# A change to a kernel

A Trainium2 kernel in raw Bass. Each change is traced through the code before it is run; then its result is given, and at the end why.

## The inputs

The reference program's inputs, by name, type and shape:

~~~text
x: float32 [4, 512, 128]
ctx_1024: float32 [4, 77, 128]
mask_BxSxS2_ff1: float32 [4, 512, 77]
mask_BxS2_bf0: bool [4, 77]
mask_BxS2_bf1: bool [4, 77]
g_xattn: float32 [4]
g_ffn: float32 [4]
L0_xattn_Wq: float32 [128, 128]
L0_xattn_bq: float32 [128]
L0_xattn_Wk: float32 [128, 128]
L0_xattn_bk: float32 [128]
L0_xattn_Wv: float32 [128, 128]
L0_xattn_bv: float32 [128]
L0_ffn_W_fc: float32 [512, 128]
L0_ffn_ln_w: float32 [512]
L0_ffn_ln_b: float32 [512]
L0_ffn_W_proj: float32 [128, 512]
L1_xattn_Wq: float32 [128, 128]
L1_xattn_bq: float32 [128]
L1_xattn_Wk: float32 [128, 128]
L1_xattn_bk: float32 [128]
L1_xattn_Wv: float32 [128, 128]
L1_xattn_bv: float32 [128]
L1_xattn_Wo: float32 [128, 128]
L1_xattn_bo: float32 [128]
L1_xattn_logit_scale: float32 [16]
L1_xattn_bias_table: float32 [257, 16]
L1_ffn_gate_w: float32 [128, 64]
L1_ffn_gate_b: float32 [64]
L1_ffn_w1: float32 [64, 128, 512]
L1_ffn_b1: float32 [64, 512]
L1_ffn_w2: float32 [64, 512, 128]
L1_ffn_b2: float32 [64, 128]
L2_xattn_ln_x_g: float32 [128]
L2_xattn_ln_x_b: float32 [128]
L2_xattn_ln_l_g: float32 [128]
L2_xattn_ln_l_b: float32 [128]
L2_xattn_qn_g: float32 [64]
L2_xattn_kn_g: float32 [64]
L2_xattn_Wq: float32 [128, 1024]
L2_xattn_Wkv: float32 [128, 2048]
L2_xattn_Wout: float32 [1024, 128]
L2_xattn_bout: float32 [128]
L2_ffn_router_w: float32 [128, 8]
L2_ffn_w1: float32 [8, 128, 352]
L2_ffn_v1: float32 [8, 128, 352]
L2_ffn_w2: float32 [8, 352, 128]
L2_ffn_bias: float32 [128]
L3_xattn_Wq: float32 [128, 128]
L3_xattn_Wk: float32 [128, 128]
L3_xattn_Wv: float32 [128, 128]
L3_xattn_Wo: float32 [128, 128]
L3_xattn_q_norm_w: float32 [8]
L3_xattn_k_norm_w: float32 [8]
L3_ffn_Wg: float32 [16, 128]
L3_ffn_We_gate: float32 [16, 64, 128]
L3_ffn_We_up: float32 [16, 64, 128]
L3_ffn_We_down: float32 [16, 128, 64]
L3_ffn_Ws_gate: float32 [256, 128]
L3_ffn_Ws_up: float32 [256, 128]
L3_ffn_Ws_down: float32 [128, 256]
L3_ffn_Wsg: float32 [1, 128]
~~~

## The kernel

This version passes the check below. Parts that the changes do not touch are left out, as marked.

~~~python
from contextlib import ExitStack, contextmanager
import concourse.bass as bass
import numpy as np
from concourse import mybir
F32 = mybir.dt.float32
BF16 = mybir.dt.bfloat16
I32 = mybir.dt.int32
U32 = mybir.dt.uint32
ALU = mybir.AluOpType
ACT = mybir.ActivationFunctionType
AX = mybir.AxisListType
B, S, D = 4, 512, 128
T = B * S
P = 128
# ... lines 15 to 17 left out
H, DH = 16, 8
QUAD, HQ = 4, 4
ROWS = HQ * SK
CH = 3
CR = -(-ROWS // CH)
NEG = -131072.0
LN_EPS = 1e-5
# ... lines 25 to 32 left out
    def sem(self, name):
        if self.phases:
            self.phases[-1].append(self.nc.alloc_semaphore(name))
            return self.phases[-1][-1]
        return self.ctx.enter_context(self.nc.semaphore(name))
# ... lines 38 to 47 left out
    c.xT = c.keep("xT", [P, T])
    c.xn = c.keep("xn", [P, T])
    c.center = c.keep("center", [P, P])
    c.mean = c.keep("mean", [P, P])
# ... lines 52 to 61 left out
    c.gates = c.keep("gates", [P, 8])
    loaded, got, x_in = c.sem("shared_loaded"), c.sem("shared_cast"), c.sem("x_loaded")
# ... lines 64 to 77 left out
        def _(act):
            act.wait_ge(loaded, 12 * 16)
            nc.scalar.activation(c.gates[:, :], c.gates[:, :], ACT.Tanh).then_inc(got, 1)
        @block.vector
        def _(dve):
            dve.wait_ge(loaded, 12 * 16)
            nc.vector.tensor_copy(c.identb[:, :], c.ident[:, :]).then_inc(got, 1)
            nc.vector.tensor_copy(c.sel[:, :], c.self[:, :]).then_inc(got, 1)
            nc.vector.memset(c.onesb[:, :], 1.0).then_inc(got, 1)
            nc.vector.tensor_reduce(c.quadmask[:, :], c.headmask[:, :].rearrange("p (g h) -> p h g", g=QUAD),
                                    AX.X, ALU.add).then_inc(got, 1)
            dve.wait_ge(got, 5)
def layer_norm(c, name, pieces, loads=None, scratch=None, eps=LN_EPS):
# ... lines 91 to 93 left out
    with ExitStack() as ctx, c.phase():
        cen = ctx.enter_context(nc.psum_tensor(name + "_cen", [P, 4, 512], F32))
        var = ctx.enter_context(nc.psum_tensor(name + "_var", [P, 4, 512], F32))
        if scratch is None:
            scratch = ctx.enter_context(nc.sbuf_tensor(name + "_scratch", [P, 6, 512], F32))
        sq, lnv, rstd = scratch[:, 0:2, :], scratch[:, 2:4, :], scratch[:, 4:6, :]
        centred, squared, var_ready, logged, rstd_ready, normed, shifted = (
            c.sem(f"{name}_{s}") for s in ("centred", "squared", "var_ready", "logged", "rstd_ready", "normed", "shifted"))
# ... lines 102 to 104 left out
                def _(sp):
                    loads(sp)
            @block.tensor
            def _(pe):
                def variance(i):
                    w = pieces[i][2]
                    pe.wait_ge(squared, i + 1)
                    nc.tensor.matmul(var[:, i % 4, :w], c.mean[:, :], sq[:, i % 2, :w],
                                     start=True, stop=True).then_inc(var_ready, 1)
# ... lines 114 to 162 left out
def norm_x(c, name, loads=None, scratch=None):
    layer_norm(c, name, [(c.xT[:, s:s + S], c.xn[:, s:s + S], S) for s in range(0, T, S)], loads, scratch)
# ... lines 165 to 169 left out
        self.loaded = c.sem("f0_loaded")
    def load(self, sp):
        for dst, src in ((self.fc, "F0_W1"), (self.proj, "F0_W2"), (self.ln, "F0_ln")):
# ... lines 173 to 182 left out
        def ps(n, shape):
            return ctx.enter_context(nc.psum_tensor(f"{name}_{n}", shape, F32))
        def sem(n):
            return c.sem(f"{name}_{n}")
# ... lines 187 to 190 left out
        sq, lnv, rstd = (sb(n, [P, 2, S]) for n in ("sq", "lnv", "rstd"))
        h, hs = sb("h", [P, RING, S]), sb("hs", [P, RING, S])
        hp, hq, hsum = sb("hp", [P, S]), sb("hq", [P, S]), sb("hsum", [P, 2, S])
        sp_, sq_, ssum = sb("sp", [P, S]), sb("sqq", [P, S]), sb("ssum", [P, 2, S])
# ... lines 195 to 199 left out
        (centred, squared, var_ready, logged, rstd_ready, normed) = (
            sem(n) for n in ("centred", "squared", "var_ready", "logged", "rstd_ready", "normed"))
# ... lines 202 to 314 left out
                def normal(b):
                    dve.wait_ge(rstd_ready, b + 1)
                    nc.vector.tensor_tensor(c.xn[:, tokens(b)], CY[:, b, :], rstd[:, b % 2, :],
                                            ALU.mult).then_inc(normed, 1)
                def variance(b):
                    dve.wait_ge(mu_sq, b + 1)
                    nc.vector.scalar_tensor_tensor(out=v[:, b, :], in0=MM[:, 1, :], scalar=1.0 / NJ, in1=mu2[:, :],
                                                   op0=ALU.mult, op1=ALU.subtract).then_inc(var_made, 1)
# ... lines 323 to 410 left out
class Router:
    def __init__(self, c, ctx, name, E, weight, bias=None):
        self.c, self.name, self.E, self.weight, self.bias = c, name, E, weight, bias
        self.w = ctx.enter_context(c.nc.sbuf_tensor(name + "_w", [P, E], F32))
        self.bb = ctx.enter_context(c.nc.sbuf_tensor(name + "_bb", [P, E], F32))
        self.loaded = c.sem(name + "_loaded")
# ... lines 417 to 421 left out
    nc, name, E, w, bb, loaded = c.nc, router.name, router.E, router.w, router.bb, router.loaded
# ... lines 423 to 432 left out
        nload = 32 if router.bias else 16
# ... lines 434 to 437 left out
            def _(pe):
                pe.wait_ge(loaded, nload)
                for t in range(TILES):
                    mm = nc.tensor.matmul(L[:, t * E:(t + 1) * E], c.xn[:, t * P:(t + 1) * P], w[:, :],
                                          start=True, stop=True)
                mm.then_inc(logits, 1)
            @block.scalar
            def _(act):
                if softmax:
                    nc.scalar.preload_act_table_set(LOG_EXP)
                    act.wait_ge(made, 2)
                    nc.scalar.activation(e[:, :, :], s[:, :, :], ACT.Exp).then_inc(exped, 1)
# ... lines 450 to 508 left out
def sorted_glu_moe(c, name, gate):
    nc, d = c.nc, c.dram
    E, F, FP, K, NJ = 8, 352, 384, 2, 3
    NT = T * K // P + E - 1
    NTP = 40
    FETCH, SEND, AHEAD = 8, 4, 6
    with ExitStack() as whole, c.phase():
        def sem(n):
            return c.sem(f"{name}_{n}")
# ... lines 518 to 526 left out
            bias = sb("bias", [P, 2])
            src, dest = sb("src", [P, NTP], U32), sb("dest", [P, NTP], U32)
# ... lines 529 to 572 left out
                    sem(n) for n in ("centred", "squared", "var_ready", "logged", "rstd_ready", "normed"))
# ... lines 574 to 592 left out
                        def variance(b):
                            pe.wait_ge(squared, b + 1)
                            if b >= 2:
                                pe.wait_ge(logged, b - 1)
                            nc.tensor.matmul(VAR[:, b % 2, :], c.mean[:, :], sq[:, b % 2, :], start=True,
                                             stop=True).then_inc(var_ready, 1)
# ... lines 599 to 643 left out
                        def square(b):
                            act.wait_ge(centred, b + 1)
                            if b >= 2:
                                act.wait_ge(var_ready, b - 1)
                            nc.scalar.activation(sq[:, b % 2, :], CEN[:, b, :], ACT.Square).then_inc(squared, 1)
# ... lines 649 to 684 left out
                        def normal(b):
                            dve.wait_ge(rstd_ready, b + 1)
                            nc.vector.tensor_tensor(c.xn[:, tokens(b)], CEN[:, b, :], rstd[:, b % 2, :],
                                                    ALU.mult).then_inc(normed, 1)
# ... lines 689 to 849 left out
                def _(sp):
                    gather(sp, 0)
# ... lines 852 to 1017 left out
        self.gate, self.up, self.down = (sb(n, [P, 10, P]) for n in ("Wg", "Wu", "Wd"))
        self.router, self.shared = sb("Wr", [P, 16]), sb("wsg", [P, P])
        self.pair = sb("pair", [48, 8, P])
        self.loaded = c.sem("f3_loaded")
    def load(self, sp):
        d = self.c.dram
        for dst, src in ((self.gate[:, :, :], "F3_Wg"), (self.up[:, :, :], "F3_Wu"), (self.down[:, :, :], "F3_Wd"),
                         (self.router[:, :], "F3_router"), (self.shared[:, :], "F3_Wsg")):
# ... lines 1026 to 1036 left out
        def ps(n, shape):
            return ctx.enter_context(nc.psum_tensor(f"{name}_{n}", shape, F32))
        def sem(n):
            return c.sem(f"{name}_{n}")
        Wg, Wu, Wd, wr, wsg, pair = (weights.gate, weights.up, weights.down, weights.router, weights.shared,
                                     weights.pair)
        sq, lnv, rstd = (sb(n, [P, 2, S]) for n in ("sq", "lnv", "rstd"))
# ... lines 1044 to 1046 left out
        dif, th, wk = sb("dif", [P, QT]), sb("th", [P, QT]), sb("wk", [P, 2, QT])
# ... lines 1048 to 1056 left out
        (centred, squared, var_ready, logged, rstd_ready, normed, pair_made) = (
            sem(n) for n in ("centred", "squared", "var_ready", "logged", "rstd_ready", "normed", "pair_made"))
# ... lines 1059 to 1070 left out
            def _(sp):
                for b in range(B):
                    sp.wait_ge(x_updated, b + 1)
                    sp.dma_start(out[:, tokens(b)], c.xT[:, tokens(b)]).then_inc(stored, 16)
                sp.wait_ge(stored, 16 * B)
            @block.tensor
            def _(pe):
                def variance(b):
                    pe.wait_ge(squared, b + 1)
                    if b >= 2:
                        pe.wait_ge(logged, b - 1)
                    nc.tensor.matmul(BP[:, b % 2, :], c.mean[:, :], sq[:, b % 2, :], start=True,
                                     stop=True).then_inc(var_ready, 1)
# ... lines 1084 to 1192 left out
                def normal(b):
                    dve.wait_ge(rstd_ready, b + 1)
                    nc.vector.tensor_tensor(c.xn[:, tokens(b)], GU[:, b, :], rstd[:, b % 2, :],
                                            ALU.mult).then_inc(normed, 1)
# ... lines 1197 to 1295 left out
class ExpertRing:
    EARLY, ROUTED, SLOTS = 8, 12, 16
    PAIRS = 32
    def __init__(self, c, ctx):
        self.slots = [self.buffers(c, ctx, i) for i in range(self.EARLY)]
        self.loaded = [c.sem(f"ring_loaded{i}") for i in range(self.SLOTS)]
# ... lines 1302 to 1309 left out
        for dst, src in zip(self.slots[slot], (self.w1_dram, self.w2_dram)):
# ... lines 1311 to 1324 left out
def capacity_moe(c, name, gate, ring):
    nc, d = c.nc, c.dram
    E, K, CAP = 64, 3, 64
    PAIRS = ring.PAIRS
    FETCH, SEND, AHEAD = 8, 4, 6
    with ExitStack() as whole, c.phase():
        def sem(n):
            return c.sem(f"{name}_{n}")
# ... lines 1333 to 1340 left out
            src, dest = sb("src", [P, PAIRS], U32), sb("dest", [P, PAIRS], U32)
# ... lines 1342 to 1373 left out
                    sem(n) for n in ("centred", "squared", "var_ready", "logged", "rstd_ready", "normed"))
# ... lines 1375 to 1396 left out
                        def variance(b):
                            pe.wait_ge(squared, b + 1)
                            if b >= 2:
                                pe.wait_ge(logged, b - 1)
                            nc.tensor.matmul(VAR[:, b % 2, :], c.mean[:, :], sq[:, b % 2, :], start=True,
                                             stop=True).then_inc(var_ready, 1)
# ... lines 1403 to 1463 left out
                        def square(b):
                            act.wait_ge(centred, b + 1)
                            if b >= 2:
                                act.wait_ge(var_ready, b - 1)
                            nc.scalar.activation(sq[:, b % 2, :], CEN[:, b, :], ACT.Square).then_inc(squared, 1)
# ... lines 1469 to 1505 left out
                        def normal(b):
                            dve.wait_ge(rstd_ready, b + 1)
                            nc.vector.tensor_tensor(c.xn[:, tokens(b)], CEN[:, b, :], rstd[:, b % 2, :],
                                                    ALU.mult).then_inc(normed, 1)
# ... lines 1510 to 1656 left out
                def _(sp):
                    for n in range(ring.ROUTED, ring.SLOTS):
                        ring.load(sp, n)
                    for n in range(ring.SLOTS, PAIRS):
                        sp.wait_ge(y_ready, n - ring.SLOTS + 1)
                        ring.load(sp, n)
                    for i in range(SEND):
                        sp.wait_ge(rows_out[i], 16 * (PAIRS // SEND))
                    gather(sp, 0)
# ... lines 1666 to 1804 left out
def latent_attention(c, name, gate):
    nc, d = c.nc, c.dram
    NP, HD, NK = 8, 64, 5
    R = B * NP
    with ExitStack() as ctx, c.phase():
        def sb(n, shape, dt=F32):
            return ctx.enter_context(nc.sbuf_tensor(f"{name}_{n}", shape, dt))
        def ps(n, shape):
            return ctx.enter_context(nc.psum_tensor(f"{name}_{n}", shape, F32))
        def sem(n):
            return c.sem(f"{name}_{n}")
        cn = sb("cn", [P, B * SK])
        Wq, Wk, Wv = (sb(n, [P, NP * P]) for n in ("Wq", "Wk", "Wv"))
        Wo = sb("Wo", [P, NP, P])
        vec = sb("vec", [P, 8])
        cv = sb("cv", [P, 2])
        blk = sb("blk", [P, P])
        ones64 = sb("ones64", [P, HD])
        keym = sb("keym", [P, B * SK], I32)
        negQ = sb("negQ", [P, B, SK], BF16)
        rowm = sb("rowm", [P, B], I32)
# ... lines 1826 to 1831 left out
        sq, clip, lnn, rn = (sb(n, [P, 2, S]) for n in ("sq", "clip", "lnn", "rn"))
# ... lines 1833 to 1836 left out
        prob = sb("prob", [P, 2 * NK, S])
        acc = sb("acc", [P, 2, S])
        lnd, rden = sb("lnd", [P, S]), sb("rden", [P, S])
        on = sb("on", [P, NP, S])
        loaded, vec_in, prep = sem("loaded"), sem("vec_in"), sem("prep")
        loads = [(Wq[:, :], "A2_Wq"), (Wk[:, :], "A2_Wk"), (Wv[:, :], "A2_Wv"), (Wo[:, :, :], "A2_Wo"),
                 (blk[:, :], "blk64"), (rowm[0:SK, :], "rowmask2")]
        nload = 16 * (len(loads) + 1)
        def start_loads(sp):
            sp.dma_start(vec[:, :], d["A2_vec"]).then_inc(vec_in, 16)
            for dst, src in loads:
                sp.dma_start(dst, d[src]).then_inc(loaded, 16)
            sp.dma_start(keym[:, :], d["keymask2"].partition_broadcast(P)).then_inc(loaded, 16)
# ... lines 1850 to 1854 left out
        TP, SP = ps("TP", [P, 2, S]), ps("SP", [P, 2, S])
        MS = ps("MS", [P, 2, S])
        DEN, O = MS[:, 0, :], MS[:, 1, :]
        QP, KP = (ps(n, [P, S]) for n in ("QP", "KP"))
# ... lines 1859 to 1892 left out
        with nc.Block() as block:
# ... lines 1894 to 2087 left out
                def rms(g):
                    act.wait_ge(ms_clipped, g + 1)
                    nc.scalar.activation(lnn[:, :, :], clip[:, :, :], ACT.Ln).then_inc(ms_log, 1)
                    act.wait_ge(ms_log, g + 1)
                    if g:
                        act.wait_ge(q_normed, g)
                        act.wait_ge(k_normed, g)
                    nc.scalar.activation(rn[:, :, :], lnn[:, :, :], ACT.Exp, scale=-0.5).then_inc(ms_rms, 1)
# ... lines 2096 to 2157 left out
            def _(dve):
# ... lines 2159 to 2192 left out
                def reduce(g, u):
# ... lines 2194 to 2318 left out
def quad_attention(c, name, gate, wq, wk, wv, bq=None, bk=None, bv=None, wo=None, bo=None,
                   mask=False, relbias=False, rope=False, more_loads=None):
    nc, d = c.nc, c.dram
    with ExitStack() as ctx, c.phase():
        def sb(n, shape, dt=F32):
            return ctx.enter_context(nc.sbuf_tensor(f"{name}_{n}", shape, dt))
        def ps(n, shape):
            return ctx.enter_context(nc.psum_tensor(f"{name}_{n}", shape, F32))
        def sem(n):
            return c.sem(f"{name}_{n}")
        adds = mask or relbias
        Wq, Wk, Wv = sb("Wq", [P, P]), sb("Wk", [P, P]), sb("Wv", [P, P])
        vec = sb("vec", [P, 8])
        cv = sb("cv", [P, 6])
        kT = sb("kT", [P, B * SK])
# ... lines 2334 to 2336 left out
        qT = sb("qT", [P, T])
        qb = sb("qb", [P, T], BF16)
        nm = sb("nm", [P, QT, P], BF16)
        negm = sb("negm", [P, 2, S], BF16)
        prob = sb("prob", [P, 8, 512])
        lnd, rden, osb, on, up = (sb(n, [P, S]) for n in ("lnd", "rden", "osb", "on", "up"))
# ... lines 2343 to 2346 left out
        if mask:
            maskT = sb("maskT", [P, B * CH, S])
            maskQ = sb("maskQ", [P, B * QT, SK])
            maskQb = sb("maskQb", [P, B * QT, SK], BF16)
        if relbias:
            biasT = sb("biasT", [P, QUAD * CH, S])
            biasQ = sb("biasQ", [P, 3, QUAD * ROWS])
            biasQb = sb("biasQb", [P, 3, QUAD * ROWS], BF16)
            keym = sb("keym", [P, B * SK], I32)
            negQ = sb("negQ", [P, B, SK], BF16)
            keep = sb("keep", [P, B * SK])
            rowm = sb("rowm", [P, B * CH], I32)
            rowkeep = sb("rowkeep", [P, B, 2 * CH])
        if rope:
            Wqp, Wkp = sb("Wqp", [P, P]), sb("Wkp", [P, P])
            blk8 = sb("blk8", [P, P])
# ... lines 2363 to 2394 stand in the diff
            "q_added", "q_made", "q_cast", "v_ready", "v_made", "consts", "exp_scale", "kb_made", "masked", "k_step",
            "k_spread", "tall_made"))
        (s_ready, s_used, nm_turned, negm_ready, t_ready, t_added, p_ready, pv_done, den_log, den_ready, o_copied,
         o_normed, y_ready, up_ready, x_updated) = (sem(n) for n in (
            "s_ready", "s_used", "nm_turned", "negm_ready", "t_ready", "t_added", "p_ready", "pv_done", "den_log",
            "den_ready", "o_copied", "o_normed", "y_ready", "up_ready", "x_updated"))
        NU = 2 * QT
        N = B * CH
        UNITS = ((0, 1, 2), (3, 4, 5), (6, 7))
        KV = B * SK
# ... lines 2405 to 2428 stand in the diff
                                             start=True, stop=False)
                        if relbias:
                            nc.tensor.matmul(out, c.identb[:, :], biasQb[:, min(t, 2), g * ROWS:(g + 1) * ROWS],
# ... lines 2432 to 2438 stand in the diff
                                             start=False, stop=False)
                        mm = nc.tensor.matmul(out, qb[quarter(g), b * S + t * P:b * S + (t + 1) * P],
                                              kexpb[quarter(g), b, :], start=not adds, stop=True)
                    mm.then_inc(s_ready, 1)
                def turn(b):
                    pe.wait_ge(s_used, (b + 1) * NU)
# ... lines 2445 to 2460 left out
                def values(n):
# ... lines 2462 to 2470 left out
                    for g in range(QUAD):
                        mm = nc.tensor.matmul(DEN[quarter(g), :], c.rowmask[0:r, i, :],
                                              prob[0:r, 4 * (n % 2) + g, :], start=i == 0, stop=i == CH - 1)
                    mm.then_inc(pv_done, 1)
                def output(b):
# ... lines 2476 to 2507 stand in the diff
                                              start=True, stop=True)
# ... lines 2509 to 2541 stand in the diff
                    scores(n)
                    if wo and i == 1 and b:
# ... lines 2544 to 2556 left out
            def _(act):
# ... lines 2558 to 2569 left out
                def denominators(b):
# ... lines 2571 to 2575 left out
                    nc.scalar.activation(rden[:, :], lnd[:, :], ACT.Exp, scale=-1.0).then_inc(den_ready, 1)
                    if b < B - 1:
                        nc.scalar.copy(osb[:, :], O[:, :]).then_inc(o_copied, 1)
                def raise_by(b):
                    act.wait_ge(y_ready if wo else o_normed, b + 1)
                    if b:
# ... lines 2582 to 2626 stand in the diff
                for n in range(N):
                    b, i = divmod(n, CH)
                    exponential(n, 0)
# ... lines 2630 to 2637 left out
            def _(dve):
                def reduce(b, u):
                    t, half = u // 2, u % 2
                    dve.wait_ge(s_ready, b * NU + u + 1)
                    if b and u == 0:
# ... lines 2643 to 2649 stand in the diff
                    nc.vector.tensor_copy(negm[:, b % 2, :], turned).then_inc(negm_ready, 1)
                def add(n, j):
                    if not adds:
# ... lines 2653 to 2655 left out
                    dve.wait_ge(t_ready, QUAD * n + g + 2)
# ... lines 2657 to 2662 left out
                    else:
                        nc.vector.scalar_tensor_tensor(
                            out=added[0:r, g:g + 2, :],
# ... lines 2666 to 2672 stand in the diff
                    nc.vector.tensor_scalar(cv[:, 0:1], cv[:, 3:4], 4.0, DH ** -0.5, ALU.min,
                                            ALU.mult).then_inc(consts, 1)
                else:
# ... lines 2676 to 2690 stand in the diff
                                            None, ALU.mult).then_inc(masked, 1)
                    nc.vector.tensor_scalar(rowkeep[0:CR, :, 0:CH], rows, -1.0, 1.0, ALU.mult,
                                            ALU.add).then_inc(masked, 1)
                    nc.vector.tensor_scalar(rowkeep[0:CR, :, CH:], rows, NEG, None, ALU.mult).then_inc(masked, 1)
                    nc.vector.tensor_scalar(keep[:, :], keym[:, :], -1.0, 1.0, ALU.mult, ALU.add).then_inc(k_step, 1)
                    dve.wait_ge(k_step, 1)
                    dve.wait_ge(k_made, 1)
                    nc.vector.tensor_tensor(kT[:, :], kT[:, :], keep[:, :], ALU.mult).then_inc(k_step, 1)
                    dve.wait_ge(k_step, 2)
# ... lines 2700 to 2715 stand in the diff
                nc.vector.tensor_tensor(
                    kexp[:, :, :].rearrange("p b (h k) -> p b h k", h=HQ),
                    kT[:, :].rearrange("p (b a k) -> p b a k", b=B, a=1).broadcast_to([P, B, HQ, SK]),
                    c.quadmask[:, :].rearrange("p (b h k) -> p b h k", b=1, k=1).broadcast_to([P, B, HQ, SK]),
                    ALU.mult).then_inc(k_spread, 1)
# ... lines 2721 to 2731 stand in the diff
                    dve.wait_ge(q_added, b + 1)
                    dve.wait_ge(q_rms, b + 1)
                    nc.vector.tensor_tensor(qT[:, b * S:(b + 1) * S], ra[:, i, :], rr[:, i, :],
                                            ALU.mult).then_inc(q_made, 1)
                def cast(b):
                    dve.wait_ge(q_made, b + 1)
                    nc.vector.tensor_copy(qb[:, b * S:(b + 1) * S], qT[:, b * S:(b + 1) * S]).then_inc(q_cast, 1)
                def spread_values(b):
                    dve.wait_ge(v_ready, b + 1)
                    for i, j in ((0, 2), (2, 3)):
                        r, n = rows_of(i), j - i
                        nc.vector.tensor_tensor(
                            vexp[0:r, b, i * P:j * P].rearrange("p (i g e) -> p i g e", i=n, g=QUAD),
# ... lines 2745 to 2765 stand in the diff
                for n in range(N):
                    b, i = divmod(n, CH)
                    units = UNITS[i] if b + 1 < B else ()
                    if mask and i == 0:
# ... lines 2770 to 2780 left out
                nc.vector.tensor_tensor(on[:, :], O[:, :], rden[:, :], ALU.mult).then_inc(o_normed, 1)
                dve.wait_ge(up_ready, B)
                nc.vector.tensor_tensor(c.xT[:, T - S:], c.xT[:, T - S:], up[:, :], ALU.add).then_inc(x_updated, 1)
                dve.wait_ge(x_updated, B)
# ... lines 2785 to 2793 stand in the diff
                        pool.wait_ge(tall_made, b)
                        rows = maskT[0:CR, b * CH:(b + 1) * CH, :]
                        nc.gpsimd.tensor_scalar(rows, rows, 1e4, -1e4, ALU.mult, ALU.add).then_inc(tall_made, 1)
                for b in range(B - 1):
# ... lines 2798 to 2801 left out
                    tokens = c.xT[:, b * S:(b + 1) * S]
                    nc.gpsimd.tensor_tensor(tokens, tokens, up[:, :], ALU.add).then_inc(x_updated, 1)
def flamingo_kernel(nc, dram, out):
    with ExitStack() as ctx:
        c = Core(nc, ctx, dram)
        load_shared(c)
        with ExitStack() as until_moe:
            ring = ExpertRing(c, until_moe)
            ternary = TernaryWeights(c, until_moe)
            quad_attention(c, "a0", 0, "L0_Wq", "L0_Wk", "L0_Wv", bq=True, bk=True, bv=True, mask=True,
                           more_loads=first_loads(c, ring, ternary))
            ternary_ffn(c, "f0", 4, ternary)
            quad_attention(c, "a1", 1, "L1_Wq", "L1_Wk", "L1_Wv", bq=True, bk=True, bv=True, wo="L1_Wo", bo=True,
                           relbias=True)
# ... lines 2816 to 2821 left out
def shape_constants():
# ... lines 2823 to 2836 left out
    def rope(n, theta):
        freqs = f(theta) ** (-np.arange(0, DH, 2, dtype=f) / f(DH))
        ang = np.arange(n, dtype=f)[:, None] * freqs[None]
        half = d % DH % (DH // 2)
# ... lines 2841 to 2844 left out
    k["kcs"] = np.stack([np.tile(kc[:, ::-1], (1, B)), np.tile(ks[:, ::-1], (1, B))], 1)
# ... lines 2846 to 2852 left out
def layout(i):
# ... lines 2854 to 2858 left out
    o["gates"] = np.tile(np.concatenate([a["g_xattn"], a["g_ffn"]])[None], (P, 1))
# ... lines 2860 to 2866 left out
    half = DH // 2
# ... lines 2868 to 2881 left out
    mt[:, :ROWS] = np.tile(m.transpose(0, 2, 1), (1, HQ, 1))
# ... lines 2883 to 2891 left out
    rk[:, :ROWS] = np.tile(km, (1, HQ))
# ... lines 2893 to 2895 left out
    bias = a["L1_xattn_bias_table"][rel].transpose(2, 1, 0)
# ... lines 2897 to 2948 left out
~~~

## The check

Each version is built for the chip and then run in the instruction-level simulator with its race detector on. The run must end, and the outputs must be finite and agree with the reference within bounds. A version can fail by a data race, a semaphore race, a deadlock, NaN or inf, wrong values, a read of memory that it has not written, or a refusal by the build. The simulator fills memory that was never written with NaN and refuses most reads of bytes that still belong to an earlier tile.

## Change 1, to the kernel above

~~~diff
--- before.py
+++ after.py
@@ -2363,32 +2363,39 @@
             qcs = sb("qcs", [P, 2, S])
             kcs = sb("kcs", [P, 2, B * SK])
             rsq, rln, rr, ra, rb = (sb(n, [P, 2, S]) for n in ("rsq", "rln", "rr", "ra", "rb"))
-        loaded, tall_in, bq_loaded, bq_cast = sem("loaded"), sem("tall_in"), sem("bq_loaded"), sem("bq_cast")
-        loads = [(Wq[:, :], d[wq]), (Wk[:, :], d[wk]), (Wv[:, :], d[wv]), (vec[:, :], d[name + "_vec"])]
+        k_in, loaded, tall_in, bq_cast = sem("k_in"), sem("loaded"), sem("tall_in"), sem("bq_cast")
+        bq_loaded = [sem(f"bq_loaded{i}") for i in range(3)]
+        first = [(Wk[:, :], d[wk]), (vec[:, :], d[name + "_vec"])]
+        loads = [(Wq[:, :], d[wq]), (Wv[:, :], d[wv])]
         if wo:
             loads.append((Wo[:, :], d[wo]))
         if mask:
             loads.append((maskQ[:, :, :], d["maskQ"]))
         if relbias:
-            loads += [(keym[:, :], d["keymask"].partition_broadcast(P)), (rowm[0:CR, :], d["rowkeymask"])]
+            first += [(keym[:, :], d["keymask"].partition_broadcast(P)), (rowm[0:CR, :], d["rowkeymask"])]
         if rope:
-            loads += [(Wqp[:, :], d[wq + "_p"]), (Wkp[:, :], d[wk + "_p"]), (blk8[:, :], d["blk8"]),
-                      (qcs[:, :, :], d["qcs"]), (kcs[:, :, :], d["kcs"])]
-        nload = 16 * len(loads)
+            first += [(Wkp[:, :], d[wk + "_p"]), (blk8[:, :], d["blk8"]), (kcs[:, :, :], d["kcs"])]
+            loads += [(Wqp[:, :], d[wq + "_p"]), (qcs[:, :, :], d["qcs"])]
+        nfirst, nload = 16 * len(first), 16 * len(loads)
         EVEN = CR - CR % 16
         def start_loads(sp):
-            if relbias:
-                sp.dma_start(biasQ[:, :, :], d["biasQ"]).then_inc(bq_loaded, 16)
+            for dst, src in first:
+                sp.dma_start(dst, src).then_inc(k_in, 16)
             for dst, src in loads:
                 sp.dma_start(dst, src).then_inc(loaded, 16)
+            if relbias:
+                for i in range(3):
+                    sp.dma_start(biasQ[:, i, :], d["biasQ"][:, i, :]).then_inc(bq_loaded[i], 16)
             if adds:
                 dst, src = (maskT, d["maskT"]) if mask else (biasT, d["biasT"])
                 sp.dma_start(dst[0:EVEN, :, :], src[0:EVEN, :, :]).then_inc(tall_in, 16)
                 sp.dma_start(dst[EVEN:CR, :, :], src[EVEN:CR, :, :]).then_inc(tall_in, 16)
-        norm_x(c, name + "_n", start_loads, prob)
-        TP, A = ps("TP", [P, QUAD, 512]), ps("A", [P, 2, 512])
-        O, DEN = ps("O", [P, 512]), ps("DEN", [P, 512])
+        TP, A, OD = ps("TP", [P, QUAD, 512]), ps("A", [P, 2, 512]), ps("OD", [P, 2, 512])
+        O, DEN = OD[:, 0, :], OD[:, 1, :]
         turned = A[:, 0, 0:S // 2].bitcast(BF16)
+        sq, lnv, rstd = prob[:, 0:2, :], prob[:, 2:4, :], prob[:, 4:6, :]
+        (centred, squared, var_ready, logged, rstd_ready, normed) = (
+            sem(n) for n in ("centred", "squared", "var_ready", "logged", "rstd_ready", "normed"))
         (k_ready, k_sq, k_ms, k_log, k_made, q_ready, q_sq, q_ms, q_log, q_rms, q_parts, q_added, q_made, q_cast,
          v_ready, v_made, consts, exp_scale, kb_made, masked, k_step, k_spread, tall_made) = (sem(n) for n in (
             "k_ready", "k_sq", "k_ms", "k_log", "k_made", "q_ready", "q_sq", "q_ms", "q_log", "q_rms", "q_parts",
@@ -2405,24 +2412,36 @@
         def quarter(g):
             return slice(32 * g, 32 * g + 32)
         with nc.Block() as block:
-            if more_loads:
-                @block.sync
-                def _(sp):
+            @block.sync
+            def _(sp):
+                start_loads(sp)
+                if more_loads:
                     more_loads(sp)
             @block.tensor
             def _(pe):
                 def maxima(b, u):
                     t, half = u // 2, u % 2
+                    bank = OD if b == 0 and half else A
                     if u == 0:
                         pe.wait_ge(q_cast, b + 1)
                         pe.wait_ge(kb_made, 1)
-                    if b * NU + u:
+                    if b == 0 and u == 0 and rope:
+                        pe.wait_ge(q_parts, 8)
+                    if b == 0 and u == 1:
+                        pe.wait_ge(logged, B)
+                        if rope:
+                            pe.wait_ge(q_log, B)
+                    if b == 0 and half == 0 and relbias and t < 3:
+                        pe.wait_ge(bq_cast, t + 1)
+                    if b == 0 and u >= 2:
+                        pe.wait_ge(s_used, u - 1)
+                    if b:
                         pe.wait_ge(s_used, b * NU + u)
                     if u == 0 and b:
                         pe.wait_ge(negm_ready, b)
                     for j in range(2):
                         g = 2 * half + j
-                        out = A[:, j, 0:ROWS]
+                        out = bank[:, j, 0:ROWS]
                         if mask:
                             nc.tensor.matmul(out.rearrange("p (h k) -> p h k", h=HQ), c.identb[:, :],
                                              maskQb[:, b * QT + t:b * QT + t + 1, :].broadcast_to([P, HQ, SK]),
@@ -2432,7 +2451,7 @@
                                              start=True, stop=False)
                     for j in range(2):
                         g = 2 * half + j
-                        out = A[:, j, 0:ROWS]
+                        out = bank[:, j, 0:ROWS]
                         if relbias:
                             nc.tensor.matmul(out.rearrange("p (h k) -> p h k", h=HQ), c.onesb[quarter(g), :],
                                              negQ[quarter(g), b:b + 1, :].broadcast_to([32, HQ, SK]),
@@ -2476,32 +2495,40 @@
                     pe.wait_ge(den_log, b + 1)
                     pe.wait_ge(o_normed, b + 1)
                     nc.tensor.matmul(DEN[:, :], Wo[:, :], on[:, :], start=True, stop=True).then_inc(y_ready, 1)
-                pe.wait_ge(loaded, nload)
                 ctxall = c.ctxrep[:, :, 0:SK]
-                nc.tensor.matmul(DEN[:, 0:KV], Wk[:, :], ctxall, start=True, stop=True).then_inc(k_ready, 1)
-                if rope:
-                    nc.tensor.matmul(O[:, 0:KV], Wkp[:, :], ctxall, start=True, stop=True).then_inc(k_ready, 1)
+                def centre(b):
+                    nc.tensor.matmul(TP[:, b, :], c.center[:, :], c.xT[:, b * S:(b + 1) * S], start=True,
+                                     stop=True).then_inc(centred, 1)
+                def variance(b):
+                    pe.wait_ge(squared, b + 1)
+                    if b >= 2:
+                        pe.wait_ge(logged, b - 1)
+                    nc.tensor.matmul(OD[:, b % 2, :], c.mean[:, :], sq[:, b % 2, :], start=True,
+                                     stop=True).then_inc(var_ready, 1)
                 def queries(b):
                     tokens = c.xn[:, b * S:(b + 1) * S]
-                    if not rope:
-                        if b >= 2:
-                            pe.wait_ge(q_made, b - 1)
-                        nc.tensor.matmul(A[:, b % 2, :], Wq[:, :], tokens, start=True, stop=True).then_inc(q_ready, 1)
-                        return
-                    if b >= 2:
-                        pe.wait_ge(q_parts, 2 * (b - 1))
-                    pair = TP if b % 2 else A
-                    nc.tensor.matmul(pair[:, 0, :], Wq[:, :], tokens, start=True, stop=True).then_inc(q_ready, 1)
-                    nc.tensor.matmul(pair[:, 1, :], Wqp[:, :], tokens, start=True, stop=True).then_inc(q_ready, 1)
+                    pe.wait_ge(normed, b + 1)
+                    nc.tensor.matmul(TP[:, b, :], Wq[:, :], tokens, start=True, stop=True).then_inc(q_ready, 1)
+                    if rope:
+                        if b < 2:
+                            pe.wait_ge(k_made, 2)
+                        else:
+                            pe.wait_ge(q_parts, 2 * (b - 1))
+                        nc.tensor.matmul(A[:, b % 2, :], Wqp[:, :], tokens, start=True, stop=True).then_inc(q_ready, 1)
                 def squares(b):
                     pe.wait_ge(q_sq, b + 1)
-                    if b == 0:
-                        pe.wait_ge(k_made, 2)
-                    if b >= 2:
+                    if b < 2:
+                        pe.wait_ge(logged, b + 3)
+                    else:
                         pe.wait_ge(q_log, b - 1)
-                    nc.tensor.matmul((DEN, O)[b % 2][:, :], blk8[:, :], rsq[:, b % 2, :], start=True,
+                    nc.tensor.matmul(OD[:, b % 2, :], blk8[:, :], rsq[:, b % 2, :], start=True,
                                      stop=True).then_inc(q_ms, 1)
                 def own_values(b):
+                    if rope:
+                        pe.wait_ge(q_parts, 2 * b + 1)
+                        pe.wait_ge(q_sq, b + 1)
+                    else:
+                        pe.wait_ge(q_cast, b + 1)
                     for i in range(CH):
                         mm = nc.tensor.matmul(TP[0:rows_of(i), b, i * P:(i + 1) * P],
                                               c.ctxrep[:, b, i * CR:i * CR + rows_of(i)], Wv[:, :],
@@ -2509,33 +2536,46 @@
                     if wo and bv and b == B - 1:
                         mm = nc.tensor.matmul(TP[:, b, 511:512], Wo[:, :], vec[:, 2:3], start=True, stop=True)
                     mm.then_inc(v_ready, 1)
+                for b in range(B - 1):
+                    centre(b)
+                pe.wait_ge(k_in, nfirst)
+                nc.tensor.matmul(A[:, 0, 0:KV], Wk[:, :], ctxall, start=True, stop=True).then_inc(k_ready, 1)
                 if rope:
-                    queries(0)
+                    nc.tensor.matmul(A[:, 1, 0:KV], Wkp[:, :], ctxall, start=True, stop=True).then_inc(k_ready, 1)
                     pe.wait_ge(k_sq, 1)
-                    nc.tensor.matmul(TP[:, 3, 0:KV], blk8[:, :], prob[:, 0, 0:KV], start=True, stop=True).then_inc(k_ms, 1)
-                    queries(1)
+                    nc.tensor.matmul(TP[:, 3, 0:KV], blk8[:, :], lnd[:, 0:KV], start=True, stop=True).then_inc(k_ms, 1)
+                    variance(0)
+                    pe.wait_ge(k_log, 1)
+                    centre(3)
+                else:
+                    centre(3)
+                    variance(0)
+                variance(1)
+                pe.wait_ge(loaded, nload)
+                queries(0)
+                variance(2)
+                queries(1)
+                variance(3)
+                if rope:
+                    queries(2)
                     squares(0)
+                    queries(3)
+                    for b in range(1, B):
+                        squares(b)
+                    for b in range(B):
+                        own_values(b)
+                else:
                     queries(2)
-                    squares(1)
+                    own_values(0)
                     queries(3)
-                    squares(2)
-                    squares(3)
-                    pe.wait_ge(q_parts, 8)
-                else:
-                    for b in range(B):
-                        queries(b)
-                for b in range(B):
-                    own_values(b)
-                pe.wait_ge(q_made, B)
-                if relbias:
-                    pe.wait_ge(bq_cast, 2)
                 if adds:
                     pe.wait_ge(masked, 1)
                 for u in range(NU):
                     maxima(0, u)
+                    if not rope and u in (2, 4, 6):
+                        own_values(u // 2)
                 turn(0)
                 pe.wait_ge(v_made, 2 * B)
-                pe.wait_ge(k_made, 2 if rope else 1)
                 for n in range(N):
                     b, i = divmod(n, CH)
                     units = UNITS[i] if b + 1 < B else ()
@@ -2582,45 +2622,78 @@
                         act.wait_ge(x_updated, b)
                     nc.scalar.activation(up[:, :], DEN[:, :] if wo else on[:, :], ACT.Identity, bias=cv[:, 2:3],
                                          scale=c.gates[:, gate:gate + 1]).then_inc(up_ready, 1)
+                def square_x(b):
+                    act.wait_ge(centred, b + 1)
+                    if b >= 2:
+                        act.wait_ge(var_ready, b - 1)
+                    nc.scalar.activation(sq[:, b % 2, :], TP[:, b, :], ACT.Square).then_inc(squared, 1)
+                def scale_x(b):
+                    act.wait_ge(var_ready, b + 1)
+                    if b >= 2:
+                        act.wait_ge(normed, b - 1)
+                    nc.scalar.activation(lnv[:, b % 2, :], OD[:, b % 2, :], ACT.Ln, bias=LN_EPS).then_inc(logged, 1)
+                    act.wait_ge(logged, b + 1)
+                    nc.scalar.activation(rstd[:, b % 2, :], lnv[:, b % 2, :], ACT.Exp, scale=-0.5)\
+                        .then_inc(rstd_ready, 1)
                 nc.scalar.preload_act_table_set(LOG_EXP)
-                act.wait_ge(loaded, nload)
+                square_x(0)
+                act.wait_ge(k_in, nfirst)
                 if relbias:
                     nc.scalar.activation(cv[:, 3:4], vec[:, 4:5], ACT.Exp).then_inc(exp_scale, 1)
+                act.wait_ge(k_ready, 1)
                 if rope:
                     def square(b):
                         act.wait_ge(q_ready, 2 * b + 1)
                         if b >= 2:
                             act.wait_ge(q_ms, b - 1)
-                        nc.scalar.activation(rsq[:, b % 2, :], (TP if b % 2 else A)[:, 0, :],
-                                             ACT.Square).then_inc(q_sq, 1)
+                        nc.scalar.activation(rsq[:, b % 2, :], TP[:, b, :], ACT.Square).then_inc(q_sq, 1)
                     def rms(b):
                         act.wait_ge(q_ms, b + 1)
-                        nc.scalar.activation(rln[:, b % 2, :], (DEN, O)[b % 2][:, :], ACT.Ln,
+                        nc.scalar.activation(rln[:, b % 2, :], OD[:, b % 2, :], ACT.Ln,
                                              bias=DH * 1e-6).then_inc(q_log, 1)
                         act.wait_ge(q_log, b + 1)
                         if b >= 2:
                             act.wait_ge(q_made, b - 1)
                         nc.scalar.activation(rr[:, b % 2, :], rln[:, b % 2, :], ACT.Exp, scale=-0.5).then_inc(q_rms, 1)
-                    act.wait_ge(k_ready, 1)
-                    nc.scalar.activation(prob[:, 0, 0:KV], DEN[:, 0:KV], ACT.Square).then_inc(k_sq, 1)
+                    nc.scalar.activation(lnd[:, 0:KV], A[:, 0, 0:KV], ACT.Square).then_inc(k_sq, 1)
+                    square_x(1)
+                    act.wait_ge(k_ms, 1)
+                    nc.scalar.activation(rden[:, 0:KV], TP[:, 3, 0:KV], ACT.Ln, bias=1e-6,
+                                         scale=1.0 / DH).then_inc(k_log, 1)
+                    scale_x(0)
+                    act.wait_ge(k_log, 1)
+                    nc.scalar.activation(osb[:, 0:KV], rden[:, 0:KV], ACT.Exp, scale=-0.5).then_inc(k_log, 1)
+                    square_x(2)
+                    scale_x(1)
+                    square_x(3)
+                    scale_x(2)
                     square(0)
-                    act.wait_ge(k_ms, 1)
-                    nc.scalar.activation(prob[:, 1, 0:KV], TP[:, 3, 0:KV], ACT.Ln, bias=1e-6,
-                                         scale=1.0 / DH).then_inc(k_log, 1)
-                    act.wait_ge(k_log, 1)
-                    nc.scalar.activation(prob[:, 2, 0:KV], prob[:, 1, 0:KV], ACT.Exp, scale=-0.5).then_inc(k_log, 1)
-                    for b in range(1, B):
+                    scale_x(3)
+                    square(1)
+                    for b in range(2, B):
+                        rms(b - 2)
                         square(b)
-                        rms(b - 1)
+                    rms(B - 2)
                     rms(B - 1)
                 else:
-                    act.wait_ge(k_ready, 1)
-                    nc.scalar.activation(kT[:, :], DEN[:, 0:KV], ACT.Identity, bias=vec[:, 1:2]).then_inc(k_made, 1)
+                    nc.scalar.activation(kT[:, :], A[:, 0, 0:KV], ACT.Identity, bias=vec[:, 1:2]).then_inc(k_made, 1)
+                    def own_queries(b):
+                        act.wait_ge(q_ready, b + 1)
+                        nc.scalar.activation(qT[:, b * S:(b + 1) * S], TP[:, b, :], ACT.Identity, bias=cv[:, 1:2],
+                                             scale=cv[:, 0:1]).then_inc(q_made, 1)
+                        nc.scalar.activation(qb[:, b * S:(b + 1) * S], TP[:, b, :], ACT.Identity, bias=cv[:, 1:2],
+                                             scale=cv[:, 0:1]).then_inc(q_cast, 1)
+                    square_x(1)
+                    scale_x(0)
+                    square_x(2)
+                    scale_x(1)
+                    square_x(3)
                     act.wait_ge(consts, 3)
-                    for b in range(B):
-                        act.wait_ge(q_ready, b + 1)
-                        nc.scalar.activation(qT[:, b * S:(b + 1) * S], A[:, b % 2, :], ACT.Identity, bias=cv[:, 1:2],
-                                             scale=cv[:, 0:1]).then_inc(q_made, 1)
+                    own_queries(0)
+                    scale_x(2)
+                    scale_x(3)
+                    for b in range(1, B):
+                        own_queries(b)
                 act.wait_ge(consts, 5 if wo and bv else 4)
                 if relbias:
                     act.wait_ge(masked, 3)
@@ -2643,7 +2716,7 @@
                         dve.wait_ge(nm_turned, b)
                     nc.vector.tensor_reduce(
                         nm[:, t, 64 * half:64 * half + 64].rearrange("p (a x) -> p a x", a=2)[:, :, 0:HQ],
-                        A[:, :, 0:ROWS].rearrange("p a (h k) -> p a h k", h=HQ),
+                        (OD if b == 0 and half else A)[:, :, 0:ROWS].rearrange("p a (h k) -> p a h k", h=HQ),
                         AX.X, ALU.max, negate=True).then_inc(s_used, 1)
                 def shift(b):
                     dve.wait_ge(nm_turned, b + 1)
@@ -2666,7 +2739,11 @@
                             in0=biasT[0:r, :, :].rearrange("p (g i) s -> p g i s", g=QUAD)[:, g:g + 2, i, :],
                             scalar=rowkeep[0:r, b, i:i + 1], in1=TP[0:r, g:g + 2, :], op0=ALU.mult,
                             op1=ALU.add).then_inc(t_added, 1)
-                dve.wait_ge(loaded, nload)
+                def normal(b):
+                    dve.wait_ge(rstd_ready, b + 1)
+                    nc.vector.tensor_tensor(c.xn[:, b * S:(b + 1) * S], TP[:, b, :], rstd[:, b % 2, :],
+                                            ALU.mult).then_inc(normed, 1)
+                dve.wait_ge(k_in, nfirst)
                 nc.vector.memset(nm[:, :, :], 0.0).then_inc(consts, 1)
                 if relbias:
                     dve.wait_ge(exp_scale, 1)
@@ -2676,15 +2753,6 @@
                     nc.vector.memset(cv[:, 0:1], DH ** -0.5).then_inc(consts, 1)
                 dve.wait_ge(consts, 2)
                 nc.vector.tensor_tensor(cv[:, 1:2], vec[:, 0:1], cv[:, 0:1], ALU.mult).then_inc(consts, 1)
-                if wo and bv:
-                    dve.wait_ge(v_ready, B)
-                    nc.vector.tensor_tensor(cv[:, 4:5], TP[:, B - 1, 511:512], vec[:, 3:4], ALU.add).then_inc(consts, 1)
-                    dve.wait_ge(consts, 4)
-                nc.vector.tensor_tensor(cv[:, 2:3], cv[:, 4:5] if wo and bv else vec[:, 3:4] if wo else vec[:, 2:3],
-                                        c.gates[:, gate:gate + 1], ALU.mult).then_inc(consts, 1)
-                if mask:
-                    nc.vector.tensor_scalar(maskQb[:, :, :], maskQ[:, :, :], 1e4, -1e4, ALU.mult,
-                                            ALU.add).then_inc(masked, 1)
                 if relbias:
                     rows = rowm[0:CR, :].rearrange("p (b i) -> p b i", b=B)
                     nc.vector.tensor_scalar(negQ[:, :, :], keym[:, :].rearrange("p (b k) -> p b k", b=B), NEG / 32,
@@ -2700,16 +2768,16 @@
                 elif rope:
                     dve.wait_ge(k_ready, 2)
                     dve.wait_ge(k_sq, 1)
-                    nc.vector.scalar_tensor_tensor(out=prob[:, 3, 0:KV], in0=DEN[:, 0:KV], scalar=vec[:, 4:5],
+                    nc.vector.scalar_tensor_tensor(out=on[:, 0:KV], in0=A[:, 0, 0:KV], scalar=vec[:, 4:5],
                                                    in1=kcs[:, 0, :], op0=ALU.mult, op1=ALU.mult).then_inc(k_made, 1)
-                    nc.vector.scalar_tensor_tensor(out=prob[:, 4, 0:KV], in0=O[:, 0:KV], scalar=vec[:, 5:6],
+                    nc.vector.scalar_tensor_tensor(out=up[:, 0:KV], in0=A[:, 1, 0:KV], scalar=vec[:, 5:6],
                                                    in1=kcs[:, 1, :], op0=ALU.mult, op1=ALU.mult).then_inc(k_made, 1)
                     dve.wait_ge(k_made, 2)
-                    nc.vector.tensor_tensor(prob[:, 5, 0:KV], prob[:, 3, 0:KV], prob[:, 4, 0:KV],
+                    nc.vector.tensor_tensor(prob[:, 6, 0:KV], on[:, 0:KV], up[:, 0:KV],
                                             ALU.add).then_inc(k_step, 1)
                     dve.wait_ge(k_step, 1)
                     dve.wait_ge(k_log, 2)
-                    nc.vector.tensor_tensor(kT[:, :], prob[:, 5, 0:KV], prob[:, 2, 0:KV], ALU.mult).then_inc(k_step, 1)
+                    nc.vector.tensor_tensor(kT[:, :], prob[:, 6, 0:KV], osb[:, 0:KV], ALU.mult).then_inc(k_step, 1)
                     dve.wait_ge(k_step, 2)
                 else:
                     dve.wait_ge(k_made, 1)
@@ -2721,11 +2789,11 @@
                 dve.wait_ge(k_spread, 1)
                 nc.vector.tensor_copy(kexpb[:, :, :], kexp[:, :, :]).then_inc(kb_made, 1)
                 def rotate(b):
-                    pair, i = TP if b % 2 else A, b % 2
+                    i = b % 2
                     dve.wait_ge(q_ready, 2 * b + 2)
-                    nc.vector.scalar_tensor_tensor(out=ra[:, i, :], in0=pair[:, 0, :], scalar=vec[:, 6:7],
+                    nc.vector.scalar_tensor_tensor(out=ra[:, i, :], in0=TP[:, b, :], scalar=vec[:, 6:7],
                                                    in1=qcs[:, 0, :], op0=ALU.mult, op1=ALU.mult).then_inc(q_parts, 1)
-                    nc.vector.scalar_tensor_tensor(out=rb[:, i, :], in0=pair[:, 1, :], scalar=vec[:, 7:8],
+                    nc.vector.scalar_tensor_tensor(out=rb[:, i, :], in0=A[:, i, :], scalar=vec[:, 7:8],
                                                    in1=qcs[:, 1, :], op0=ALU.mult, op1=ALU.mult).then_inc(q_parts, 1)
                     dve.wait_ge(q_parts, 2 * b + 2)
                     nc.vector.tensor_tensor(ra[:, i, :], ra[:, i, :], rb[:, i, :], ALU.add).then_inc(q_added, 1)
@@ -2745,21 +2813,38 @@
                             TP[0:r, b, i * P:j * P].rearrange("p (i g e) -> p i g e", i=n, g=QUAD),
                             c.rowmask[0:r, i:j, :].rearrange("p i (g e) -> p i g e", g=1)
                             .broadcast_to([r, n, QUAD, 32]), ALU.mult).then_inc(v_made, 1)
-                for b in range(B):
-                    if rope:
+                normal(0)
+                normal(1)
+                if mask:
+                    dve.wait_ge(loaded, nload)
+                    nc.vector.tensor_scalar(maskQb[:, :, :], maskQ[:, :, :], 1e4, -1e4, ALU.mult,
+                                            ALU.add).then_inc(masked, 1)
+                normal(2)
+                normal(3)
+                if rope:
+                    dve.wait_ge(loaded, nload)
+                    for b in range(B):
                         rotate(b)
-                    cast(b)
+                        cast(b)
+                reduce(0, 0)
+                reduce(0, 1)
                 if mask:
                     dve.wait_ge(tall_in, 32)
                     nc.vector.tensor_scalar(maskT[0:CR, 0:CH, :], maskT[0:CR, 0:CH, :], 1e4, -1e4, ALU.mult,
                                             ALU.add).then_inc(tall_made, 1)
-                reduce(0, 0)
-                reduce(0, 1)
                 for b in range(B):
+                    if wo and bv and b == B - 1:
+                        dve.wait_ge(v_ready, B)
+                        nc.vector.tensor_tensor(cv[:, 4:5], TP[:, b, 511:512], vec[:, 3:4],
+                                                ALU.add).then_inc(consts, 1)
                     spread_values(b)
                     if b < 3:
                         reduce(0, 2 * b + 2)
                         reduce(0, 2 * b + 3)
+                if wo and bv:
+                    dve.wait_ge(consts, 4)
+                nc.vector.tensor_tensor(cv[:, 2:3], cv[:, 4:5] if wo and bv else vec[:, 3:4] if wo else vec[:, 2:3],
+                                        c.gates[:, gate:gate + 1], ALU.mult).then_inc(consts, 1)
                 shift(0)
                 if relbias:
                     dve.wait_ge(tall_in, 32)
@@ -2785,9 +2870,9 @@
             @block.gpsimd
             def _(pool):
                 if relbias:
-                    pool.wait_ge(bq_loaded, 16)
-                    nc.gpsimd.tensor_copy(biasQb[:, 0:1, :], biasQ[:, 0:1, :]).then_inc(bq_cast, 1)
-                    nc.gpsimd.tensor_copy(biasQb[:, 1:3, :], biasQ[:, 1:3, :]).then_inc(bq_cast, 1)
+                    for i in range(3):
+                        pool.wait_ge(bq_loaded[i], 16)
+                        nc.gpsimd.tensor_copy(biasQb[:, i:i + 1, :], biasQ[:, i:i + 1, :]).then_inc(bq_cast, 1)
                 if mask:
                     pool.wait_ge(tall_in, 32)
                     for b in range(1, B):
~~~

### Trace

1. Hunks in the diff's order.
- Loads: split into `first`/`k_in` and `loads`/`loaded`; biasQ arrives as three DMAs on `bq_loaded[i]`.
- `norm_x` is gone. O and DEN become `OD` [P,2,512], and sq/lnv/rstd alias prob slots 0-5. Six norm semaphores are added.
- `maxima`: batch 0 odd halves use OD, with new waits.
- PE: k, centre, variance, queries, squares and own_values are interleaved over TP, A and OD.
- ACT: square_x, scale_x, own_queries; rope k scratch moves to lnd/rden/osb.
- DVE: normal(b), later cv and maskQb writes, reduce from OD; rope k scratch in on/up/prob[6].
- Pool: three casts into biasQb.

2. Space. TP 4 + A 2 + OD 2 = 8 banks of 2 KiB, exactly the eight that PSUM has. SBUF gains no tensor. KV fits, since kT's width already went into one bank. The new semaphore names add about nine to the phase.

3. Who loads each operand before its first read? Wk, vec, keym, rowm, Wkp, blk8 and kcs are in `first`; PE, ACT and DVE each wait `k_in` for nfirst, the full count. Wq, Wv, Wo and Wqp are read by PE after `loaded, nload`. maskQ and qcs are read by DVE after its own `dve.wait_ge(loaded, nload)` under mask or rope. Of the tensors on `k_in` and `loaded`, the relbias layer's DVE needs only vec, keym and rowm, so the lost wait costs nothing. Each biasQ slice has its own semaphore at 16, so no partial counts mix.

4. Non-rope, the TP banks. centre(b) writes bank b; square_x(b) waits centred b+1; variance(b) waits squared b+1; scale_x waits var_ready; normal(b) waits rstd_ready b+1. queries(b) overwrites bank b after normed b+1, which follows both reads. own_values(b) overwrites it after q_cast b+1, the later of ACT's two reads; the Trainium skill states ACT is strict FIFO.

5. Does the non-rope order deadlock? ACT reaches own_queries(0) after square_x(3), which needs var_ready 2 and centred 4, both early on PE. q_ready 1 needs normed 1, from scale_x(0). PE then does variance(2) (squared 3, logged 1), queries(1) (normed 2) and variance(3) (squared 4, logged 2). queries(2) needs normed 3, from scale_x(2), which ACT issues after own_queries(0) with normed 1 and var_ready 3 met. own_values(0) needs q_cast 1. queries(3) needs normed 4, from scale_x(3). Every wait has an earlier supplier.

6. Two-slot scratch. square_x(2) reuses sq[0] after var_ready 1; square_x(3) after var_ready 2. scale_x(2) waits normed 1 before rstd[0]. variance(2) waits logged 1 before OD[0]. Ordered.

7. maxima(0,u). u=0 uses A after q_cast 1 and kb_made 1; kb_made follows k_made, hence the A[0] read. u=1 uses OD after logged 4. u=2 waits s_used 1, the A read of u=0; u=3 waits s_used 2, the OD read of u=1; u=7 waits 6. Bias casts: t=0,1,2 wait bq_cast 1,2,3, and later t reuse slice 2. `masked` 1 is maskQb or negQ. For b≥1 the bank is A and s_used b*8+u is waited; reduce picks the same bank by the same test.

8. Interleaved values. own_values(1), (2), (3) follow u=2, 4, 6. DVE runs reduce 0,1, spread 0, reduce 2,3, spread 1, reduce 4,5, spread 2, reduce 6,7, spread 3. u=6 needs s_used 5, given by reduce 4, which waits only for spread(1) and v_ready 2, issued after u=2. spread(2) needs v_ready 3, issued after u=4 with s_used 3. spread(3) needs v_ready 4, after u=6. No cycle.

9. Rope, k part. The k matmuls go to A[0] and A[1]. ACT squares A[0] into lnd; DVE waits k_ready 2 and k_sq 1. k_ms writes TP[3] before centre(3), and centre(3) waits k_log 1, so ACT's Ln read is over. DVE's kT needs k_log 2, which ACT gives after scale_x(0), needing variance(0), issued before the k_log wait. queries(0) takes A[0] after k_made 2; DVE had k_sq first, so ACT's read is covered too.

10. Rope, q part. squares(0) waits logged 3, the last Ln on OD[0]; squares(1) logged 4; squares(2) and (3) q_log 1 and 2. queries(2) writes A[0] after q_parts 2; rotate(0) comes after normal(3), which needs scale_x(3), preceded on ACT by square(0) with q_ready 1. variance(3) is issued before queries(2), so this resolves. queries(3) waits q_parts 4: rotate(1) follows rotate(0)'s q_rms 1, from rms(0), fed by squares(0), placed before queries(3). ACT's rms(0) follows square(1), q_ready 3. square(3) needs q_ms 2, from squares(1), issued after queries(3). rms(2) needs q_made 1. Complete.

11. Rope reuse. own_values(b) waits q_parts 2b+1 and q_sq b+1, the two readers of TP[b]. maxima u=0 waits q_parts 8, so both A banks are free; u=1 waits q_log 4 as well. Can square(b) and rotate(b) read TP[b] together? Yes, nothing orders them. The Trainium skill's PSUM page counts read against read on one bank as a chip collision. The pair stood unordered before too, in the first bank of each pair, and two reads lose no value; a small residual risk under this simulator.

12. Removed PE waits on q_made and k_made. kexp precedes kb_made on DVE. qT precedes q_cast: in rope cast waits q_made, otherwise ACT writes qT just before qb on a FIFO queue. Scores follow those waits. OD is reused by values after turn(0) waits s_used 8.

13. Constants. consts goes memset, cv0, cv1 = 3, then cv4 and cv2 = 5, or cv2 = 4; ACT waits 5 or 4 before the exponentials. DVE's path to cv2 needs only own_values and maxima, both free of that ACT wait. TP[3] column 511 is read before spread(3), and PE waits v_made 8 before overwriting TP.

14. prob. exponential(0) overwrites slots 0-3; slots 0-1 are free after ACT's var_ready 4. Slots 2-7 are free once normed 4 has reached PE, and ACT through q_ready; slot 6 is read by DVE before kb_made.

15. Forecast: no fault found. The riskiest access is maxima(0,1) writing OD, recently variance and rms storage; `pe.wait_ge(logged, B)` and `pe.wait_ge(q_log, B)` close it. What remains is the unordered TP read pair and left-out lines. A pass is expected.

Verdict before the run: it passes the check (chance of passing: 86 in 100).

### Result

The version passed the check. It also gave the right result on a Trainium2 chip.

## Why change 1 passed

A near version failed with a data race:

~~~text
PsumBankConflict: PSUM bank conflict (core 0): PE WRITE(a1_TP) and the earlier DVE READ(a1_TP) both use PSUM bank 3, partitions 0-31, and nothing orders them: the earlier instruction is DVE instruction #182 and engine PE is only synchronized with DVE instructions through #181.
Prior Instruction I-2153 : DVE TensorTensor wait:S[a1_v_ready]>=4 out=[dt.float32@a1_cv_set+4:[[6, 128], [1, 1]]] in=[dt.float32@a1_TP_set+2047:[[2048, 128], [1, 1]], dt.float32@a1_vec_set+3:[[8, 128], [1, 1]]] op=AluOpType.add  update:S[a1_consts]++1
[cut]
~~~

From that version to this one:

~~~diff
--- before.py
+++ after.py
@@ -2834,4 +2834,8 @@
                                             ALU.add).then_inc(tall_made, 1)
                 for b in range(B):
+                    if wo and bv and b == B - 1:
+                        dve.wait_ge(v_ready, B)
+                        nc.vector.tensor_tensor(cv[:, 4:5], TP[:, b, 511:512], vec[:, 3:4],
+                                                ALU.add).then_inc(consts, 1)
                     spread_values(b)
                     if b < 3:
@@ -2839,6 +2843,4 @@
                         reduce(0, 2 * b + 3)
                 if wo and bv:
-                    dve.wait_ge(v_ready, B)
-                    nc.vector.tensor_tensor(cv[:, 4:5], TP[:, B - 1, 511:512], vec[:, 3:4], ALU.add).then_inc(consts, 1)
                     dve.wait_ge(consts, 4)
                 nc.vector.tensor_tensor(cv[:, 2:3], cv[:, 4:5] if wo and bv else vec[:, 3:4] if wo else vec[:, 2:3],
~~~

The case could most easily have broken at the `cv[:, 4:5]` read of `TP[:, b, 511:512]`, in bank 3. Before its next writes to TP, PE takes `pe.wait_ge(v_made, 2 * B)`, which is 8. That count comes from `spread_values(3)` and covers only DVE work up to it.

Here the read stands before `spread_values(b)` at `b == B - 1`. DVE is strict FIFO by the Trainium skill, so `v_made` 8 implies that the read is over.

The near version put the read after the loop. Its message says that DVE #182, the add with `wait:S[a1_v_ready]>=4` and input `a1_TP_set+2047`, is unordered with a PE write to bank 3, while PE knows DVE only through #181. Offset 2047 is bank 3, column 511. Likely #181 is the last spread and the PE write an early attention score; the message names neither.

`dve.wait_ge(v_ready, B)` orders the read after the matmul that made the value, not before the next write. In the kernel before the change the read stood ahead of every spread, so the same `v_made` wait covered it.

The deciding rule, from the message and the code: a wait covers the other engine only up to the instruction that gives the count. The near version on a chip: not run.

The trace in hindsight. The forecast was right. Step 13 decided it: "read before spread(3), and PE waits v_made 8".

Step 11 is false: "nothing orders them" and "stood unordered before too". `rotate(0)` follows `rstd_ready` 4, given after `square(0)`; `rotate(1)` to `rotate(3)` follow `q_rms` 1 to 3, given after `square(1)` to `square(3)`. Earlier, `k_log` 2 and the same `q_rms` counts ordered them. Step 15 repeats the error in "unordered TP read pair". Step 11's "two reads lose no value" is false as well: the PSUM page it cites says that colliding reads return wrong data. The order just named, not that claim, makes the pair safe.

Step 8, "waits only for spread(1) and v_ready 2": `reduce(0, 4)` also waits `s_ready` 5, from u=4. Step 13, "needs only own_values and maxima": the mask layer also waits `tall_in` 32. Neither makes a cycle.

Step 14 rests on the left-out body of `exponential`. The code, not the pass, removes the step 11 doubt.

To carry over. When a read of a PSUM bank is moved on its engine, check that it still stands before the instruction whose increment the bank's next writer waits for; a wait for the producer does not hold back that writer.
